# Planner rules for handing row sums to the Scalar engine and the cost assumed for narrow own-pair work, in a planned multi-engine DLRM tower

A Trainium2 kernel in raw Bass, reviewed for correctness before it was run.

## The reference

~~~python
import numpy as np
import jax
import jax.numpy as jnp
def _softmax(x, axis=-1):
    return jax.nn.softmax(x, axis=axis)
def _gelu(x):
    return jax.nn.gelu(x, approximate=True)
def _silu(x):
    return jax.nn.silu(x)
def _sigmoid(x):
    return jax.nn.sigmoid(x)
def _layernorm(x, axis=-1, eps=1e-05):
    m = jnp.mean(x, axis=axis, keepdims=True)
    v = jnp.var(x, axis=axis, keepdims=True)
    return (x - m) / jnp.sqrt(v + eps)
def _scatter_add(tgt, idx, src, axis=0):
    return tgt.at[idx].add(src)
def _segment_sum(src, seg, n):
    return jax.ops.segment_sum(src, seg, n)
kernel_name = 'mk_dlrm_tower_d1_rec_r8_09a21f'
def setup_inputs(seed: int=0):
    np.random.seed(seed)
    _w = jnp.asarray
    def _rec_inputs():
        import jax
        import jax.numpy as jnp
        _tk = jax.random.key(seed)
        dense_ctx = jax.random.normal(jax.random.fold_in(_tk, 190), (1024, 16), jnp.float32)
        ids = jnp.stack([jax.random.randint(jax.random.fold_in(_tk, 200 + f), (1024,), 0, v, jnp.int32) for f, v in enumerate([1000, 1000, 12500, 1250, 125000, 125000, 1000, 1250, 125000, 1000, 12500, 12500, 1000, 1250, 1250, 1250, 12500, 12500, 1250, 1000, 1250, 12500, 12500, 1000, 1250, 1250, 12500, 1000, 1000, 1000, 1000, 1000])], axis=1)
        tbl_0 = 0.05 * jax.random.normal(jax.random.fold_in(_tk, 500 + 0), (1000, 64), jnp.float32)
        tbl_1 = 0.05 * jax.random.normal(jax.random.fold_in(_tk, 500 + 1), (1000, 64), jnp.float32)
        tbl_2 = 0.05 * jax.random.normal(jax.random.fold_in(_tk, 500 + 2), (12500, 64), jnp.float32)
        tbl_3 = 0.05 * jax.random.normal(jax.random.fold_in(_tk, 500 + 3), (1250, 64), jnp.float32)
        tbl_4 = 0.05 * jax.random.normal(jax.random.fold_in(_tk, 500 + 4), (125000, 64), jnp.float32)
        tbl_5 = 0.05 * jax.random.normal(jax.random.fold_in(_tk, 500 + 5), (125000, 64), jnp.float32)
        tbl_6 = 0.05 * jax.random.normal(jax.random.fold_in(_tk, 500 + 6), (1000, 64), jnp.float32)
        tbl_7 = 0.05 * jax.random.normal(jax.random.fold_in(_tk, 500 + 7), (1250, 64), jnp.float32)
        tbl_8 = 0.05 * jax.random.normal(jax.random.fold_in(_tk, 500 + 8), (125000, 64), jnp.float32)
        tbl_9 = 0.05 * jax.random.normal(jax.random.fold_in(_tk, 500 + 9), (1000, 64), jnp.float32)
        tbl_10 = 0.05 * jax.random.normal(jax.random.fold_in(_tk, 500 + 10), (12500, 64), jnp.float32)
        tbl_11 = 0.05 * jax.random.normal(jax.random.fold_in(_tk, 500 + 11), (12500, 64), jnp.float32)
        tbl_12 = 0.05 * jax.random.normal(jax.random.fold_in(_tk, 500 + 12), (1000, 64), jnp.float32)
        tbl_13 = 0.05 * jax.random.normal(jax.random.fold_in(_tk, 500 + 13), (1250, 64), jnp.float32)
        tbl_14 = 0.05 * jax.random.normal(jax.random.fold_in(_tk, 500 + 14), (1250, 64), jnp.float32)
        tbl_15 = 0.05 * jax.random.normal(jax.random.fold_in(_tk, 500 + 15), (1250, 64), jnp.float32)
        tbl_16 = 0.05 * jax.random.normal(jax.random.fold_in(_tk, 500 + 16), (12500, 64), jnp.float32)
        tbl_17 = 0.05 * jax.random.normal(jax.random.fold_in(_tk, 500 + 17), (12500, 64), jnp.float32)
        tbl_18 = 0.05 * jax.random.normal(jax.random.fold_in(_tk, 500 + 18), (1250, 64), jnp.float32)
        tbl_19 = 0.05 * jax.random.normal(jax.random.fold_in(_tk, 500 + 19), (1000, 64), jnp.float32)
        tbl_20 = 0.05 * jax.random.normal(jax.random.fold_in(_tk, 500 + 20), (1250, 64), jnp.float32)
        tbl_21 = 0.05 * jax.random.normal(jax.random.fold_in(_tk, 500 + 21), (12500, 64), jnp.float32)
        tbl_22 = 0.05 * jax.random.normal(jax.random.fold_in(_tk, 500 + 22), (12500, 64), jnp.float32)
        tbl_23 = 0.05 * jax.random.normal(jax.random.fold_in(_tk, 500 + 23), (1000, 64), jnp.float32)
        tbl_24 = 0.05 * jax.random.normal(jax.random.fold_in(_tk, 500 + 24), (1250, 64), jnp.float32)
        tbl_25 = 0.05 * jax.random.normal(jax.random.fold_in(_tk, 500 + 25), (1250, 64), jnp.float32)
        tbl_26 = 0.05 * jax.random.normal(jax.random.fold_in(_tk, 500 + 26), (12500, 64), jnp.float32)
        tbl_27 = 0.05 * jax.random.normal(jax.random.fold_in(_tk, 500 + 27), (1000, 64), jnp.float32)
        tbl_28 = 0.05 * jax.random.normal(jax.random.fold_in(_tk, 500 + 28), (1000, 64), jnp.float32)
        tbl_29 = 0.05 * jax.random.normal(jax.random.fold_in(_tk, 500 + 29), (1000, 64), jnp.float32)
        tbl_30 = 0.05 * jax.random.normal(jax.random.fold_in(_tk, 500 + 30), (1000, 64), jnp.float32)
        tbl_31 = 0.05 * jax.random.normal(jax.random.fold_in(_tk, 500 + 31), (1000, 64), jnp.float32)
        _rk = jax.random.fold_in(_tk, 7)
        W_top1 = 0.0441942 * jax.random.normal(jax.random.fold_in(_tk, 801), (512, 512), jnp.float32)
        W_top2 = 0.0441942 * jax.random.normal(jax.random.fold_in(_tk, 802), (512, 256), jnp.float32)
        W_top3 = 0.0625 * jax.random.normal(jax.random.fold_in(_tk, 803), (256, 1), jnp.float32)
        b_top1 = jnp.zeros((512,), jnp.float32)
        b_top2 = jnp.zeros((256,), jnp.float32)
        return (dense_ctx, ids, tbl_0, tbl_1, tbl_2, tbl_3, tbl_4, tbl_5, tbl_6, tbl_7, tbl_8, tbl_9, tbl_10, tbl_11, tbl_12, tbl_13, tbl_14, tbl_15, tbl_16, tbl_17, tbl_18, tbl_19, tbl_20, tbl_21, tbl_22, tbl_23, tbl_24, tbl_25, tbl_26, tbl_27, tbl_28, tbl_29, tbl_30, tbl_31, W_top1, b_top1, W_top2, b_top2, W_top3)
    dense_ctx, ids, tbl_0, tbl_1, tbl_2, tbl_3, tbl_4, tbl_5, tbl_6, tbl_7, tbl_8, tbl_9, tbl_10, tbl_11, tbl_12, tbl_13, tbl_14, tbl_15, tbl_16, tbl_17, tbl_18, tbl_19, tbl_20, tbl_21, tbl_22, tbl_23, tbl_24, tbl_25, tbl_26, tbl_27, tbl_28, tbl_29, tbl_30, tbl_31, W_top1, b_top1, W_top2, b_top2, W_top3 = _rec_inputs()
    def _L0_rec_setup():
        import jax, jax.numpy as jnp
        import numpy as np
        key = jax.random.key(seed)
        k1, k2 = jax.random.split(key)
        B, F, D = (512, 32, 64)
        P = F * (F - 1) // 2
        x = jax.random.normal(k1, (B, F, D), dtype=jnp.float32)
        W = jax.random.normal(k2, (P, D, D), dtype=jnp.float32) * (1.0 / np.sqrt(D))
        return {'x': x, 'W': W}
    _L0_rec_all = _L0_rec_setup()
    _L0_rec_in = {k: v for k, v in _L0_rec_all.items() if k in ('W',)}
    del _L0_rec_all
    return {'dense_ctx': dense_ctx, 'ids': ids, 'tbl_0': tbl_0, 'tbl_1': tbl_1, 'tbl_2': tbl_2, 'tbl_3': tbl_3, 'tbl_4': tbl_4, 'tbl_5': tbl_5, 'tbl_6': tbl_6, 'tbl_7': tbl_7, 'tbl_8': tbl_8, 'tbl_9': tbl_9, 'tbl_10': tbl_10, 'tbl_11': tbl_11, 'tbl_12': tbl_12, 'tbl_13': tbl_13, 'tbl_14': tbl_14, 'tbl_15': tbl_15, 'tbl_16': tbl_16, 'tbl_17': tbl_17, 'tbl_18': tbl_18, 'tbl_19': tbl_19, 'tbl_20': tbl_20, 'tbl_21': tbl_21, 'tbl_22': tbl_22, 'tbl_23': tbl_23, 'tbl_24': tbl_24, 'tbl_25': tbl_25, 'tbl_26': tbl_26, 'tbl_27': tbl_27, 'tbl_28': tbl_28, 'tbl_29': tbl_29, 'tbl_30': tbl_30, 'tbl_31': tbl_31, 'W_top1': W_top1, 'b_top1': b_top1, 'W_top2': W_top2, 'b_top2': b_top2, 'W_top3': W_top3, 'L0_rec_W': _L0_rec_in['W']}
def reference(dense_ctx, ids, tbl_0, tbl_1, tbl_2, tbl_3, tbl_4, tbl_5, tbl_6, tbl_7, tbl_8, tbl_9, tbl_10, tbl_11, tbl_12, tbl_13, tbl_14, tbl_15, tbl_16, tbl_17, tbl_18, tbl_19, tbl_20, tbl_21, tbl_22, tbl_23, tbl_24, tbl_25, tbl_26, tbl_27, tbl_28, tbl_29, tbl_30, tbl_31, W_top1, b_top1, W_top2, b_top2, W_top3, L0_rec_W):
    import jax
    import jax.numpy as jnp
    def _L0_rec_ref(x, W):
        import jax, jax.numpy as jnp
        import numpy as np
        F = x.shape[1]
        idx_i, idx_j = np.triu_indices(F, k=1)
        xi = x[:, idx_i, :]
        xj = x[:, idx_j, :]
        left = jnp.einsum('bpd,pde->bpe', xi, W)
        out = jnp.sum(left * xj, axis=-1)
        return out
    e = jnp.stack([tbl_0[ids[:, 0]], tbl_1[ids[:, 1]], tbl_2[ids[:, 2]], tbl_3[ids[:, 3]], tbl_4[ids[:, 4]], tbl_5[ids[:, 5]], tbl_6[ids[:, 6]], tbl_7[ids[:, 7]], tbl_8[ids[:, 8]], tbl_9[ids[:, 9]], tbl_10[ids[:, 10]], tbl_11[ids[:, 11]], tbl_12[ids[:, 12]], tbl_13[ids[:, 13]], tbl_14[ids[:, 14]], tbl_15[ids[:, 15]], tbl_16[ids[:, 16]], tbl_17[ids[:, 17]], tbl_18[ids[:, 18]], tbl_19[ids[:, 19]], tbl_20[ids[:, 20]], tbl_21[ids[:, 21]], tbl_22[ids[:, 22]], tbl_23[ids[:, 23]], tbl_24[ids[:, 24]], tbl_25[ids[:, 25]], tbl_26[ids[:, 26]], tbl_27[ids[:, 27]], tbl_28[ids[:, 28]], tbl_29[ids[:, 29]], tbl_30[ids[:, 30]], tbl_31[ids[:, 31]]], axis=1)
    z = _L0_rec_ref(e, L0_rec_W)
    z = z.reshape(z.shape[0], -1)
    h = jnp.concatenate([z, dense_ctx], axis=1)
    h = jnp.maximum(h @ W_top1 + b_top1, 0.0)
    h = jnp.maximum(h @ W_top2 + b_top2, 0.0)
    y = h @ W_top3
    return y
_drawn_inputs = setup_inputs
def setup_inputs(seed=0):
    import zlib
    import numpy as np
    out = dict(_drawn_inputs(seed))
    spreads = {'b_top1': (0.0, 0.1), 'b_top2': (0.0, 0.1)}
    factors = {}
    for name, (base, spread) in spreads.items():
        noise = np.random.default_rng([zlib.crc32(name.encode()), seed]).standard_normal(out[name].shape)
        drawn = base * np.exp(spread * noise) if base else spread * noise
        out[name] = jnp.asarray(drawn.astype(out[name].dtype))
    for name, factor in factors.items():
        out[name] = (out[name] * factor).astype(out[name].dtype)
    return out
~~~

## The kernel before

This version passed the check below.

Parts that the change does not touch are left out, as marked.

~~~python
from contextlib import ExitStack
import numpy as np
import concourse.bass as bass
from concourse import mybir
ALU = mybir.AluOpType
ACT = mybir.ActivationFunctionType
AX = mybir.AxisListType
F32 = mybir.dt.float32
P = 128
B = 1024
F = 32
D = 64
FP = F // 2
BANK = 512
QB = 256
QUARTERS = B // QB
QT = QB // P
TILES = B // P
NPAIR = F * (F - 1) // 2
NCTX = 16
UNITS = [(0, 1), (1, 1), (2, 2), (4, 2), (6, 2)]
LAST = QUARTERS - 1
CHUNKS = 4
SUMS = 64
H1, H2 = 512, 256
MLP_SUMS = H1 // P + H2 // P + 1
RING = 3
LAG = 2
TURN = 4
COLUMN_PRODS = 6
ROW_PRODS = 5
BATCHES = {0: [1, 1, 1, 1, 1, 1, 1, 1, 2, 2, 2, 2], 1: [2, 2, 2, 2, 2, 2, 4]}
MLP_STAGES = [("zT", 0), ("layer1", 0), ("layer1", 1), ("layer1", 2), ("layer1", 3), ("layer2", 0), ("layer2", 1), ("layer3", 0)]
MLP_APART = 6
X_WAIT, MLP_WAIT, LATER = 14, 20, 2
WORK, NARROW, OWN, SUM, SET, TRANSPOSE, LAYER, SWITCH, RELOAD = 0.87, 1.2, 1.85, 0.215, 0.15, 0.12, 1.72, 0.1, 0.12
MULTIPLY, ROWSUM_DVE, ROWSUM_ACT, ROWSUM_POOL, COPY, RELU, SIGNAL = 1.23, 1.23, 3.9, 4.8, 0.6, 0.47, 0.12
GATHER, LANDING, W_FIRST, W_PAIR = 2.5, 9.5, 6.0, 0.1
ACT_SLACK, DVE_SLACK, MARGIN, NEAR, LAST_LEAD, POOL_AFTER = 1.5, 0.6, 1.0, 0.3, 0.04, 4.0
def first_pair(i):
    return sum(F - 1 - a for a in range(i))
def pair(i, j):
    return first_pair(i) + j - i - 1
def w_base(m):
    return sum(F - 2 * a for a in range(m))
W_COLUMNS = w_base(FP)
def row_chunks(m):
    return [] if m > 10 else {3: [12, 8], 2: [12, 7], 1: [12, 8], 0: [12, 7]}.get(m, [12])
def column_groups(m):
    return [k for k in range(m + 1, FP) if not any(c <= k < c + 4 for c in row_chunks(m))]
ROW_UNITS = [(m, c) for m in range(FP - 1, -1, -1) for c in row_chunks(m)]
def make_parts():
    parts, single = [], None
    for m in range(FP - 1, -1, -1):
        ks = column_groups(m)
        if m % 8 == 0:
            parts.append(m)
        if len(ks) % 2:
            if single is None:
                single = (m, ks[-1])
            else:
                parts.append((single, (m, ks[-1])))
                single = None
            ks = ks[:-1]
        parts += [((m, k), (m, k + 1)) for k in reversed(ks[::2])]
    return parts
PARTS = make_parts()
OWN_PARTS = [a for a, x in enumerate(PARTS) if isinstance(x, int)]
def make_work():
    columns, rows = [], []
    for u, (first, tiles) in enumerate(UNITS):
        if tiles == QT:
            columns += [("own" if a in OWN_PARTS else "columns", u, (a,)) for a in range(len(PARTS))]
        else:
            plain = [a for a in range(len(PARTS)) if a not in OWN_PARTS]
            columns += [("columns", u, (a, b)) for a, b in zip(plain[::2], plain[1::2])] + [("own", u, tuple(OWN_PARTS))]
        for m in range(FP - 1, -1, -1):
            rows += [("rows", u, first + t, m, c) for c in row_chunks(m) for t in range(tiles)]
    return columns, rows
def until(pieces):
    return [sum(x[1] <= u for x in pieces) for u in range(len(UNITS))]
def width(u):
    return P * UNITS[u][1]
def quarter(u):
    return UNITS[u][0] // QT
def last_unit(q):
    return max(u for u in range(len(UNITS)) if quarter(u) == q)
def before(u):
    return last_unit(quarter(u) - 2) if quarter(u) >= 2 else None
def least_field(x):
    if x[0] == "rows":
        return x[3]
    return min(m for a in x[2] for m in (fields_of(PARTS[a])))
def fields_of(part):
    return range(part, part + 8) if isinstance(part, int) else [m for m, k in part]
def z_row(v):
    return 32 * (v % 4) + 2 * (v % SUMS // 4)
def w1_rows():
    index = np.zeros((P, CHUNKS), np.int32)
    for a, part in enumerate(PARTS):
        if a in OWN_PARTS:
            for g in range(4):
                for r in (0, 1):
                    m = part + 2 * g + 1 - r
                    index[z_row(2 * a + g // 2) + r, g % 2] = pair(2 * m, 2 * m + 1)
            continue
        for half, (m, k) in enumerate(part):
            for odd in (0, 1):
                for j in (0, 1):
                    index[z_row(2 * a + odd) + j, half] = pair(2 * m + odd, 2 * k + j)
    of = np.zeros(2 * P, np.int32)
    for n, (m, c) in enumerate(ROW_UNITS):
        for odd in (0, 1):
            for j in range(8):
                of[16 * n + 8 * odd + j] = pair(2 * m + odd, 2 * c + j)
    of[2 * P - NCTX:] = NPAIR + np.arange(NCTX)
    index[:, 2:] = of.reshape(2, P).T
    return index
def make_batches():
    batches = []
    for u in range(len(UNITS)):
        m = FP
        for n in BATCHES.get(u, [2] * (FP // 2)):
            batches.append((u, list(range(m - 1, m - 1 - n, -1))))
            m -= n
    return batches
def make_sums(work):
    return [(w, p, o, 2 * a + o) for w, x in enumerate(work) if x[0] != "rows" for p, a in enumerate(x[2]) for o in (0, 1)]
class Order:
    def __init__(self):
        self.columns, self.rows = make_work()
        self.columns_until, self.rows_until = until(self.columns), until(self.rows)
        self.batches = make_batches()
        self.plan, self.work = [], []
        self.pe = self.dve = self.act = self.pool = self.bank = 0.0
        self.fill, self.held, self.x_work = None, False, 0
        self.end = []
        self.left = [0.0] * RING
        self.column_work, self.row_work, self.waiting = [], [], []
        self.row_end, self.sum_end, self.z_end = {}, {}, {}
        self.turns = self.batch = 0
        self.x_ready = {}
        self.mlp, self.stage, self.mlp_ready, self.mlp_work = 0, 0, 0.0, -99
        self.w_ready, t = {}, W_FIRST
        for m in range(FP - 1, -1, -1):
            t += (2 * (F - 1 - 2 * m) - 1) * W_PAIR
            self.w_ready[m] = t
    def unit_of(self, n):
        return self.columns[min(n, len(self.columns) - 1)][1]
    def done(self, u):
        return len(self.column_work) >= self.columns_until[u] and len(self.row_work) >= self.rows_until[u]
    def landed(self, u, m):
        first, tiles = UNITS[u]
        begin, v = GATHER * FP * first, before(u)
        if v is not None:
            if not self.done(v):
                return None
            begin = max(begin, max(e for e, x in zip(self.end, self.work) if x[1] <= v))
        return begin + GATHER * tiles * (FP - m) + LANDING
    def on_pe(self, what, begin, length):
        late = begin > self.pe + 0.01
        self.pe = max(begin, self.pe) + (SWITCH if what != self.fill else RELOAD if late else 0) + length
        self.fill = what
    def on_act(self, length):
        self.act = max(self.act, self.pe + SIGNAL) + length
        return self.act
    def by_act(self, n):
        self.act = max(self.act, self.end[self.row_work[n]] + SIGNAL) + ROWSUM_ACT
        self.row_end[n] = self.act
        self.plan += [("rowsum0", self.row_work[n]), ("rowsum1", self.row_work[n])]
    def by_dve(self, n):
        self.dve = max(self.dve, self.end[self.row_work[n]] + SIGNAL) + ROWSUM_DVE
        self.row_end[n] = self.dve
        self.plan.append(("rowsum", self.row_work[n]))
    def by_pool(self, n):
        self.pool = max(self.pool, self.end[self.row_work[n]] + SIGNAL) + ROWSUM_POOL
        self.row_end[n] = self.pool
        self.plan.append(("poolsum", self.row_work[n]))
    def sum_rows(self, now, limit):
        gathered = self.landed(len(UNITS) - 1, 0)
        while self.waiting:
            ready = self.end[self.row_work[self.waiting[0]]] + SIGNAL
            if max(self.act, ready) <= now + ACT_SLACK:
                self.by_act(self.waiting.pop(0))
            elif gathered is not None and max(self.pool, gathered - POOL_AFTER, ready) <= now + ACT_SLACK:
                self.by_pool(self.waiting.pop(0))
            elif max(self.dve, ready) + ROWSUM_DVE <= limit + DVE_SLACK:
                self.by_dve(self.waiting.pop(0))
            else:
                return
    def force_rows(self):
        n = self.waiting.pop(0)
        ready = self.end[self.row_work[n]] + SIGNAL
        (self.by_dve if max(self.dve, ready) + ROWSUM_DVE <= max(self.act, ready) + ROWSUM_ACT else self.by_act)(n)
    def x_candidate(self):
        if self.batch < len(self.batches) and not self.held:
            q, fields = self.batches[self.batch]
            rows = self.landed(q, fields[-1])
            if rows is not None:
                return max(rows, self.bank) + SIGNAL
        return None
    def sum_candidate(self):
        n = TURN * self.turns
        if n + TURN > len(self.column_work) or self.end[self.column_work[n + TURN - 1]] + SIGNAL > self.pe + NEAR:
            return None
        u = self.unit_of(n)
        return max(self.pe, self.z_end[u - 1] + SIGNAL) if u and n == self.columns_until[u - 1] else self.pe
    def mlp_candidate(self):
        q = self.mlp
        if q > LAST or q == LAST and self.stage:
            return None
        what, n = MLP_STAGES[self.stage]
        if what == "zT":
            rows = self.rows_until[last_unit(q)]
            if len(self.row_work) < rows or any(r < rows for r in self.waiting):
                return None
            ready = max(self.row_end[r] for r in range(rows))
        elif (what, n) == ("layer1", 0):
            if last_unit(q) not in self.z_end:
                return None
            ready = max(self.z_end[last_unit(q)], self.mlp_ready)
        else:
            ready = self.mlp_ready
        if n % 2 == 0 and what != "zT":
            if len(self.work) - self.mlp_work < MLP_APART:
                return None
            ready = max(ready, self.bank)
        return max(ready + SIGNAL + NEAR, self.pe)
    def column_candidate(self):
        n = len(self.column_work)
        if n == len(self.columns) or n >= COLUMN_PRODS and n - COLUMN_PRODS not in self.sum_end:
            return None
        x = self.columns[n]
        ready = self.x_ready.get((x[1], least_field(x)))
        if ready is None:
            return None
        ready = max(ready, self.left[len(self.work) % RING]) + SIGNAL
        return max([self.pe, ready] + [self.w_ready[m] for a in x[2] for m in fields_of(PARTS[a])])
    def row_candidate(self):
        n = len(self.row_work)
        if n == len(self.rows):
            return None
        u, m = self.rows[n][1], self.rows[n][3]
        if (u, m) not in self.x_ready or u > self.unit_of(len(self.column_work)) + 1:
            return None
        if quarter(u) - 2 >= self.mlp and self.stage == 0:
            return None
        ready = max(self.x_ready[u, m], self.left[len(self.work) % RING]) + SIGNAL
        if n >= ROW_PRODS:
            if n - ROW_PRODS not in self.row_end:
                return None
            ready = max(ready, self.row_end[n - ROW_PRODS] - WORK)
        return max(self.pe, ready, self.w_ready[m])
    def take_x(self, begin):
        q, fields = self.batches[self.batch]
        self.on_pe("x", begin, SET + UNITS[q][1] * len(fields) * TRANSPOSE)
        self.plan.append(("x", self.batch))
        self.bank = self.on_act(COPY)
        for m in fields:
            self.x_ready[q, m] = self.bank
        self.batch += 1
    def take_sum(self, begin):
        self.on_pe("sum", begin, 2 * TURN * SUM)
        for n in range(TURN * self.turns, TURN * (self.turns + 1)):
            self.plan.append(("sum", n))
            self.sum_end[n] = self.pe
        self.turns += 1
        u = self.unit_of(n)
        if n + 1 == self.columns_until[u]:
            self.z_end[u] = self.on_act(COPY)
    def take_mlp(self, begin):
        what, n = MLP_STAGES[self.stage]
        self.on_pe("x", begin, {"zT": SET + 4 * TRANSPOSE, "layer3": LAYER / 2}.get(what, LAYER))
        self.plan.append((what, self.mlp if what == "zT" else (self.mlp, n)))
        self.held = what not in ("zT", "layer3") and n % 2 == 0
        if not self.held:
            self.bank = self.mlp_ready = self.on_act(COPY if what in ("zT", "layer3") else 2 * RELU)
            self.mlp_work = len(self.work)
        else:
            self.mlp_ready = self.pe
        self.stage += 1
        if self.stage == len(MLP_STAGES):
            self.mlp, self.stage = self.mlp + 1, 0
    def take_work(self, x, begin):
        narrow = x[0] != "rows" and UNITS[x[1]][1] < QT
        length = (2 * OWN if narrow else OWN) if x[0] == "own" else NARROW if narrow else WORK
        self.on_pe(x[0] == "own", begin, length)
        self.sum_rows(max(begin, self.pe - length), self.pe + SIGNAL)
        w, n = len(self.work), len(self.row_work)
        begin = max(self.dve, self.pe + SIGNAL)
        if x[0] == "rows" and n >= ROW_PRODS:
            begin = max(begin, self.row_end[n - ROW_PRODS])
        self.dve = begin + (2 if x[0] == "own" else 1.1 if narrow else 1) * MULTIPLY
        self.work.append(x)
        self.end.append(self.dve)
        self.left[w % RING] = self.dve
        self.plan.append(("work", w))
        if x[0] == "rows":
            self.waiting.append(n)
            self.row_work.append(w)
        else:
            self.column_work.append(w)
    def next(self):
        found = {"x": self.x_candidate(), "sum": self.sum_candidate(), "mlp": self.mlp_candidate(),
                 "row": self.row_candidate(), "column": self.column_candidate()}
        found = {what: begin for what, begin in found.items() if begin is not None}
        if not found:
            if self.waiting:
                self.force_rows()
                return True
            return False
        delay = {what: begin + (MARGIN if what == "x" else 0) for what, begin in found.items()}
        soon = max(self.pe + NEAR / 2, min(delay.values()) + NEAR / 6)
        found = {what: begin for what, begin in found.items() if delay[what] <= soon}
        work = "row" in found or "column" in found
        if work and self.fill not in ("sum", "x"):
            if len(self.work) - self.x_work < X_WAIT and self.batches[self.batch % len(self.batches)][0] >= LATER:
                found.pop("x", None)
            if len(self.work) - self.mlp_work < MLP_WAIT:
                found.pop("mlp", None)
        if "x" in found:
            self.take_x(found["x"])
            self.x_work = len(self.work)
        elif "sum" in found:
            self.take_sum(found["sum"])
        elif "mlp" in found:
            self.take_mlp(found["mlp"])
        else:
            ahead = len(self.row_work) / len(self.rows) - len(self.column_work) / len(self.columns)
            lead = LAST_LEAD if len(self.row_work) >= self.rows_until[-2] else 0
            if "row" in found and ("column" not in found or ahead <= lead):
                self.take_work(self.rows[len(self.row_work)], found["row"])
            else:
                self.take_work(self.columns[len(self.column_work)], found["column"])
        return True
def make_plan():
    order = Order()
    while order.next():
        pass
    plan, last = order.plan, LAST
    if ("zT", last) not in plan:
        plan.append(("zT", last))
    plan.append(("early", last))
    plan += [("sum", n) for n in range(TURN * order.turns, len(order.columns))]
    plan += [("layer1", (last, n)) for n in range(4)] + [("layer2", (last, n)) for n in range(2)] + [("layer3", (last, 0))]
    own = min(w for w, x in enumerate(order.work) if x[0] == "own")
    for n in (0, 1):
        plan.insert(plan.index(("work", own - 3 * (2 - n))), ("wT", n))
    return plan, order.work, order.batches
def dlrm_tower(nc, dense_ctx, ids, tables, W, W1, b1, W2, b2, W3, w1_index, out):
    plan, work, batches = make_plan()
    ctx = ExitStack()
    with ctx:
        def sb(name, shape, dt=F32):
            return ctx.enter_context(nc.sbuf_tensor(name, shape, dt))
        def sem(name):
            return ctx.enter_context(nc.semaphore(name))
        ids_sb = sb("ids_sb", [P, TILES, F], mybir.dt.int32)
        w1_index_sb = sb("w1_index_sb", [P, CHUNKS], mybir.dt.int32)
        rows = sb("rows", [P, 2 * QT, F * D])
        w_sb = sb("w_sb", [P, W_COLUMNS, D])
        X = sb("X", [P, 2 * FP, QB])
        column_products = sb("column_products", [P, COLUMN_PRODS, 2, BANK])
        row_products = sb("row_products", [P, ROW_PRODS, 2, BANK])
        ident = sb("ident", [P, P])
        ones_window = sb("ones_window", [P, 62])
        z_nat = sb("z_nat", [P, 2 * QT, 2 * P])
        z = sb("z", [P, CHUNKS, QB])
        h1 = sb("h1", [P, H1 // P, QB])
        h2 = sb("h2", [P, H2 // P, QB])
        y = sb("y", [1, QB])
        w1_sb = sb("w1_sb", [P, CHUNKS, H1])
        w2_sb = sb("w2_sb", [P, H1 // P, H2])
        w3_sb = sb("w3_sb", [P, H2 // P])
        b1_sb = sb("b1_sb", [P, H1 // P])
        b2_sb = sb("b2_sb", [P, H2 // P])
        left = ctx.enter_context(nc.psum_tensor("left", [P, RING, 2, BANK], F32))
        turned = ctx.enter_context(nc.psum_tensor("turned", [P, BANK], F32))
        z_sum = ctx.enter_context(nc.psum_tensor("z_sum", [P, BANK], F32))
        ids_loaded = sem("ids_loaded")
        index_loaded = sem("index_loaded")
        context_loaded = [sem(f"context_loaded{b}") for b in (0, 1)]
        w1_loaded = sem("w1_loaded")
        mlp_loaded = sem("mlp_loaded")
        w_loaded = [sem(f"w_loaded{m}") for m in range(FP)]
        rows_gathered = [[sem(f"rows_gathered{u}_{m}") for m in range(FP)] for u in range(len(UNITS))]
        ident_zeroed = sem("ident_zeroed")
        ident_ready = sem("ident_ready")
        window_ready = sem("window_ready")
        transposed = sem("transposed")
        copied = sem("copied")
        projected = sem("projected")
        multiplied = sem("multiplied")
        dve_summed = sem("dve_summed")
        act_summed = sem("act_summed")
        pool_summed = sem("pool_summed")
        halved = sem("halved")
        summed = sem("summed")
        z_copied = sem("z_copied")
        layer_summed = sem("layer_summed")
        layer_copied = sem("layer_copied")
        y_stored = sem("y_stored")
        slot, freed = {}, []
        turn, turn_freed = {}, []
        copies = {}
        for what, n in plan:
            if what == "work":
                slot[what, n] = len(freed)
                freed.append((multiplied, n + 1))
            elif what in ("x", "zT", "wT"):
                turn[what, n] = len(turn_freed)
                copies[what, n] = len(copies) + 1
                turn_freed.append((copied, len(copies)))
            elif what == "early":
                for piece in (0, 1):
                    slot[what, piece] = len(freed)
                    freed.append((layer_copied, MLP_SUMS * n + 2 * piece + 2))
            elif (what, n) == ("layer2", (LAST, 0)):
                slot["layer2"] = len(freed)
                freed.append((layer_copied, MLP_SUMS * n[0] + 6))
            elif what in ("layer1", "layer2") and n[0] < LAST and n[1] % 2 == 0 or what == "layer3":
                turn[what, n] = len(turn_freed)
                turn_freed.append((layer_copied, MLP_SUMS * n[0] + {"layer1": n[1] + 2, "layer2": 6, "layer3": 7}[what]))
        def claim(eng, n):
            if n >= RING:
                eng.wait_ge(*freed[n - RING])
            return n % RING
        def claim_turned(eng, n):
            if n:
                eng.wait_ge(*turn_freed[n - 1])
        x_ready = {(q, m): copies["x", n] for n, (q, fields) in enumerate(batches) for m in fields}
        columns_before, rows_before = [], []
        for x in work:
            n = len(columns_before)
            columns_before.append(sum(a[0] != "rows" for a in work[:n]))
            rows_before.append(sum(a[0] == "rows" for a in work[:n]))
        row_work = [w for w, x in enumerate(work) if x[0] == "rows"]
        column_work = [w for w, x in enumerate(work) if x[0] != "rows"]
        columns_until, rows_until = until([work[w] for w in column_work]), until([work[w] for w in row_work])
        sums = make_sums(work)
        sums_until = [sum(a <= w for a, p, o, v in sums) for w in column_work]
        dve_sums = [n for what, n in plan if what == "rowsum"]
        act_sums = [n for what, n in plan if what == "rowsum1"]
        pool_sums = [n for what, n in plan if what == "poolsum"]
        work_until = [max(w + 1 for w, x in enumerate(work) if x[1] <= u) for u in range(len(UNITS))]
        def wait_row_sums(eng, n):
            last = row_work[n - 1]
            for by, pieces in ((dve_summed, dve_sums), (act_summed, act_sums), (pool_summed, pool_sums)):
                done = sum(w <= last for w in pieces)
                if done:
                    eng.wait_ge(by, done)
        def z_nat_free(eng, u):
            if before(u) is not None:
                eng.wait_ge(transposed, copies["zT", quarter(before(u))])
        def place(u):
            first, tiles = UNITS[u]
            column = first % QT * P
            return quarter(u) % 2 * FP, slice(column, column + P * tiles)
        block = ctx.enter_context(nc.Block())
        @block.sync
        def _(sp):
            sp.dma_start(ids_sb[:, :, :], ids.rearrange("(t p) f -> p t f", p=P)).then_inc(ids_loaded, 16)
            for m in range(FP - 1, -1, -1):
                for i in (2 * m, 2 * m + 1):
                    if i < F - 1:
                        a, pairs, odd = first_pair(i), F - 1 - i, i % 2
                        column = w_base(m) + 1 + odd
                        sp.dma_start(w_sb[D * odd:D * odd + D, column:column + pairs, :],
                                     W[a:a + pairs].rearrange("p d e -> d p e")).then_inc(w_loaded[m], 16)
                if m == FP // 2:
                    sp.dma_start(w1_index_sb[:, :], w1_index).then_inc(index_loaded, 16)
            context = dense_ctx.rearrange("(q t p) f -> q p t f", p=P, t=QT)
            for q in (0, 1):
                sp.dma_start(z_nat[:, QT * q:QT * (q + 1), 2 * P - NCTX:], context[q]).then_inc(context_loaded[q], 16)
            sp.dma_start(w2_sb[:, :, :], W2.rearrange("(c p) n -> p c n", p=P)).then_inc(mlp_loaded, 16)
            with nc.allow_non_contiguous_dma(reason="a few hundred words"):
# ... lines 477 to 487 left out
        def _(pool):
# ... lines 489 to 493 left out
            for u, (first, tiles) in enumerate(UNITS):
                if before(u) is not None:
                    pool.wait_ge(multiplied, work_until[before(u)])
                if u == 2:
# ... lines 498 to 529 left out
        def _(dve):
# ... lines 531 to 534 left out
            def multiply(w):
                dve.wait_ge(projected, w + 1)
                x, s = work[w], slot["work", w] % RING
                if x[0] != "rows":
# ... lines 539 to 543 left out
                    for p, part in enumerate(PARTS[a] for a in x[2]):
                        columns = slice(2 * span * p, 2 * span * (p + 1))
                        to, of = column_products[:, a % COLUMN_PRODS, :, columns], left[:, s, :, columns]
                        if x[0] == "own":
                            for r in (0, 1):
                                rows_of, n = slice(D * r, D * r + D), base + part + 1 - r
                                by = X[rows_of, n:n + 7:2, of_batch]
                                if p == 0 and len(x[2]) == 1:
                                    ins = nc.vector.tensor_tensor(to[rows_of].rearrange("p o (g b) -> p (o g) b", b=span),
                                                                  of[rows_of].rearrange("p o (g b) -> p (o g) b", b=span),
# ... lines 554 to 559 left out
                        else:
                            (m, k), (m2, k2) = part
                            n = base + k
                            if k == k2 and len(x[2]) == 1:
                                ins = nc.vector.tensor_tensor(to.rearrange("p o (g b) -> p (o g) b", b=span),
                                                              of.rearrange("p o (g b) -> p (o g) b", b=span),
# ... lines 566 to 601 left out
        @block.scalar
        def _(act):
            def copy_x(n):
                u, fields = batches[n]
                act.wait_ge(transposed, copies["x", n])
                if before(u) is not None:
                    act.wait_ge(multiplied, work_until[before(u)])
                base, of_batch = place(u)
                a, b = fields[-1], fields[0] + 1
                ins = nc.scalar.activation(X[:, base + a:base + b, of_batch],
                                           turned[:, 0:width(u) * (b - a)].rearrange("p (k b) -> p k b", b=width(u)), ACT.Copy)
                ins.then_inc(copied, 1)
            def copy_wT(n):
                act.wait_ge(transposed, copies["wT", n])
                for i, m in enumerate(range(15 - 8 * n, 7 - 8 * n, -2)):
                    ins = nc.scalar.activation(w_sb[D:P, w_base(m) + 1, :], turned[0:D, D * i:D * (i + 1)], ACT.Copy)
                ins.then_inc(copied, 1)
            def row_sum(w, o):
                x, n = work[w], rows_before[w]
                act.wait_ge(multiplied, w + 1)
                z_nat_free(act, x[1])
                for j in range(8):
                    tile, column = x[2] % (2 * QT), 16 * ROW_UNITS.index(x[3:5]) + 8 * o + j
# ... lines 625 to 628 left out
            def z_free(q):
                if q:
                    act.wait_ge(layer_summed, MLP_SUMS * (q - 1) + H1 // P)
            def copy_z_sum(u):
                act.wait_ge(summed, SUMS * (u + 1))
                z_free(quarter(u))
                base, of_batch = place(u)
                nc.scalar.activation(z[:, 0:2, of_batch], z_sum[:, 0:2 * width(u)].rearrange("p (c b) -> p c b", b=width(u)),
                                     ACT.Copy).then_inc(z_copied, 1)
            def copy_zT(q):
                act.wait_ge(transposed, copies["zT", q])
                z_free(q)
                nc.scalar.activation(z[:, 2:4, :], turned[:, :].rearrange("p (c b) -> p c b", b=QB),
                                     ACT.Copy).then_inc(copied, 1)
            def relu(what, q, n):
                act.wait_ge(mlp_loaded, 64)
                if what == "layer1":
                    bank = left[:, slot["early", n // 2] % RING, n % 2, 0:QB] if q == QUARTERS - 1 else turned[:, n % 2 * QB:n % 2 * QB + QB]
# ... lines 647 to 650 left out
                if q < QUARTERS - 1:
                    sums += 1 - n % 2
                act.wait_ge(layer_summed, MLP_SUMS * q + sums)
                nc.scalar.activation(to[:, n, :], bank, ACT.Relu, bias=bias[:, n:n + 1]).then_inc(layer_copied, 1)
            for what, n in plan:
# ... lines 656 to 659 left out
                elif what in ("rowsum0", "rowsum1"):
                    row_sum(n, what == "rowsum1")
                elif what == "sum" and n + 1 in columns_until:
                    copy_z_sum(columns_until.index(n + 1))
                elif what == "zT":
                    copy_zT(n)
                elif what in ("layer1", "layer2") and n[1] % 2:
                    relu(what, n[0], n[1] - 1)
                    relu(what, *n)
                elif what == "layer3":
                    act.wait_ge(layer_summed, MLP_SUMS * (n[0] + 1))
                    if n[0]:
                        act.wait_ge(y_stored, 16 * n[0])
                    nc.scalar.activation(y[:, :], turned[0:1, 0:QB], ACT.Copy).then_inc(layer_copied, 1)
        @block.tensor
        def _(pe):
            def transpose_x(n):
                u, fields = batches[n]
                first, tiles = UNITS[u]
                if n == 0:
                    pe.wait_ge(ident_ready, 1)
                for m in fields:
                    pe.wait_ge(rows_gathered[u][m], 16 * 2 * tiles)
                claim_turned(pe, turn["x", n])
                for m in fields:
                    for t in range(tiles):
                        column = width(u) * (m - fields[-1]) + P * t
                        ins = nc.tensor.transpose(turned[:, column:column + P],
                                                  rows[:, (first + t) % (2 * QT), 2 * D * m:2 * D * (m + 1)], ident[:, :])
# ... lines 689 to 707 left out
            def project(w):
                x = work[w]
                s, (base, of_batch), span = claim(pe, slot["work", w]), place(x[1]), width(x[1])
                pe.wait_ge(copied, x_ready[x[1], least_field(x)])
                if before(x[1]) is None:
                    for m in [x[3]] if x[0] == "rows" else sorted({m for a in x[2] for m in fields_of(PARTS[a])}):
                        pe.wait_ge(w_loaded[m], 32 if m < FP - 1 else 16)
# ... lines 715 to 737 left out
            def reduce(n):
                u = work[column_work[n]][1]
                begin, span = 0 if n == 0 else sums_until[n - 1], width(u)
                if n == 0:
                    pe.wait_ge(window_ready, 3)
                pe.wait_ge(multiplied, column_work[n] + 1)
                if begin == SUMS * u and u:
                    pe.wait_ge(z_copied, u)
                for i in range(begin, sums_until[n]):
                    w, p, o, v = sums[i]
                    r, t = v % 4, v // 4
# ... lines 749 to 752 left out
            def layer1(q, n, chunks, begins, ends):
# ... lines 754 to 758 left out
                if q == QUARTERS - 1:
                    use = slot["early", n // 2]
                    bank = left[:, claim(pe, use) if begins and n % 2 == 0 else use % RING, n % 2, 0:QB]
                else:
                    if n % 2 == 0:
                        claim_turned(pe, turn["layer1", (q, n)])
                    bank = turned[:, n % 2 * QB:n % 2 * QB + QB]
                for c in chunks:
                    ins = nc.tensor.matmul(bank, w1_sb[:, c, n * P:(n + 1) * P], z[:, c, :],
                                           start=(begins and c == chunks[0]), stop=(ends and c == chunks[-1]))
                if ends:
                    ins.then_inc(layer_summed, 1)
            def layer2(q, n):
                if n and q == QUARTERS - 1:
                    return
                halves = (0, 1) if q == QUARTERS - 1 else (n,)
# ... lines 775 to 797 left out
            for what, n in plan:
# ... lines 799 to 808 left out
                elif what == "early":
                    for i in range(H1 // P):
                        layer1(n, i, [2, 3], True, False)
                elif what == "layer1":
                    layer1(*n, *(([0, 1], False, True) if n[0] == LAST else ([2, 3, 0, 1], True, True)))
                elif what == "layer2":
                    layer2(*n)
                elif what == "layer3":
                    layer3(n[0])
def kernel(**inputs):
    import concourse.bacc as _bacc
    from concourse.bass_utils import run_bass_kernel_spmd as _run
    nc = _bacc.Bacc("TRN2", target_bir_lowering=False, num_devices=1)
    arrays = {}
    def given(name, a):
        a = np.ascontiguousarray(a)
        arrays[f"in_{name}_dram"] = a
        return nc.dram_tensor(f"in_{name}_dram", a.shape, mybir.dt.from_np(a.dtype), kind="ExternalInput").ap()
# ... lines 827 to 830 left out
    out = nc.dram_tensor("out_0_dram", (B, 1), F32, kind="ExternalOutput").ap()
# ... lines 832 to 835 left out
~~~

## The change

The kernel builds one plan from a small cost model, and every compute engine walks that plan in order. The change makes the planner keep a row sum off the Scalar engine when the copy of the next transposed X batch is expected while that sum would still be running. The Pool or Vector engine may take the sum instead, or it waits, so the copy that feeds the matmuls starts on time. The assumed TensorE time of a narrow own-pair piece is also lowered from twice `OWN` to 1.3 times.

~~~diff
--- before.py
+++ after.py
@@ -175,13 +175,19 @@
     def by_pool(self, n):
         self.pool = max(self.pool, self.end[self.row_work[n]] + SIGNAL) + ROWSUM_POOL
         self.row_end[n] = self.pool
         self.plan.append(("poolsum", self.row_work[n]))
+    def copy_expected(self, begin):
+        if self.batch == len(self.batches):
+            return False
+        u, fields = self.batches[self.batch]
+        landed = self.landed(u, fields[-1])
+        return landed is not None and begin < landed + SIGNAL < begin + ROWSUM_ACT
     def sum_rows(self, now, limit):
         gathered = self.landed(len(UNITS) - 1, 0)
         while self.waiting:
             ready = self.end[self.row_work[self.waiting[0]]] + SIGNAL
-            if max(self.act, ready) <= now + ACT_SLACK:
+            if max(self.act, ready) <= now + ACT_SLACK and not self.copy_expected(max(self.act, ready)):
                 self.by_act(self.waiting.pop(0))
             elif gathered is not None and max(self.pool, gathered - POOL_AFTER, ready) <= now + ACT_SLACK:
                 self.by_pool(self.waiting.pop(0))
             elif max(self.dve, ready) + ROWSUM_DVE <= limit + DVE_SLACK:
@@ -282,9 +288,9 @@
         if self.stage == len(MLP_STAGES):
             self.mlp, self.stage = self.mlp + 1, 0
     def take_work(self, x, begin):
         narrow = x[0] != "rows" and UNITS[x[1]][1] < QT
-        length = (2 * OWN if narrow else OWN) if x[0] == "own" else NARROW if narrow else WORK
+        length = (1.3 * OWN if narrow else OWN) if x[0] == "own" else NARROW if narrow else WORK
         self.on_pe(x[0] == "own", begin, length)
         self.sum_rows(max(begin, self.pe - length), self.pe + SIGNAL)
         w, n = len(self.work), len(self.row_work)
         begin = max(self.dve, self.pe + SIGNAL)
~~~

## The check

The check is the build for the chip, then a run in the instruction-level simulator with its race detector on. The run must end, and the outputs must be finite and agree with the reference within bounds. The ways it can end:

A. it passes
B. a data race: two accesses to the same memory (SBUF, PSUM or DRAM) that nothing orders, a PSUM bank conflict among them
C. a semaphore race: a wait that different increments can meet, or an increment or clear that is not ordered with a wait and can change what the wait sees
D. deadlock or hang: instructions wait on each other for ever, whether the build finds the cycle, the simulator stops, or the run times out
E. NaN or inf turns up in an output or on the way
F. wrong values: finite, but they differ from the reference by more than the check allows
G. a read of memory that was never written or still holds another tile's data, or an access out of bounds
H. the build refuses the kernel: no space, an operand or instruction that the hardware rules do not allow, or a check of the builder such as low-precision accumulation
I. the chip stops the program with an error

## The review, before the run

Only `Order` changes. No emitted instruction, shape, dtype or semaphore formula is edited. The edit can reorder the plan and move row sums between engines, so the question is whether the waits derived from the plan hold for another legal plan.

**The new function.** `landed` may return None, and `landed is not None` guards it. The end of `batches` is guarded too. `take_work` calls `sum_rows` before appending to `work` and `end`, so the two lists match in length when `landed` zips them.

**Planner progress.** When the Scalar engine is refused, the sum goes to Pool or DVE, or stays in `waiting`. A stalled row makes `row_candidate` return None, while X and column candidates go on. If nothing is left, `force_rows` takes the first sum in `waiting` without consulting the new test. In units 0 and 1 the landings are 2.5 or 5 µs apart (10 before the last batch of unit 1) against a window of 3.9, so the Scalar engine takes few sums there. DVE takes them when PE idles. This costs time only.

**Row product ring (5).** Row n is planned only when `n - ROW_PRODS` is in `row_end`, so its sum is earlier in the plan. `waiting` is popped from the front, so each engine sums in rising w. `wait_row_sums` counts pieces with `w <= last` per engine, which holds for any split.

**Pool.** Its condition is unchanged. It needs `gathered`, hence `done(2)`, so the last gather's `multiplied` wait refers to planned work. No cycle.

**`turned`.** X is refused while `held`, so nothing claims the bank between the two halves of a layer pair. The two `wT` entries go 6 and 3 works before the first own piece. That piece is column 15 of unit 0, before MLP 0 can start, so the insertion cannot split a pair.

**`left`, `column_products`, `z_sum`.** Slot claims, `sum_end` and `z_copied` all refer to earlier plan entries.

**`z_nat`.** Rows of quarter q should follow zT(q-2). The test `quarter(u) - 2 >= self.mlp and self.stage == 0` would let unit 4 rows through if MLP 0 were still mid-stage. Those rows start near work 186 and MLP 0 starts near work 62, so about 120 works would have to pass first.

**Least trusted: MLP progress.** Two conditions are not enforced:
- `copy_z_sum` waits in `z_free` for layer 1 of the previous quarter, but `sum_candidate` does not check that it is planned.
- MLP 2 must be finished when work runs out, or have only layer 3 left with its gap of `MLP_APART` works complete, because otherwise `len(self.work) - self.mlp_work < MLP_APART` ends by returning None for ever. A missing layer 3 would leave `layer_summed` short and hang the end.

A full unit has 32 column and 30 row pieces, 62 works and 8 sum turns. Even at one MLP stage per sum turn, layer 1 is planned about 32 works after zT, well before the next unit's final sum. All eight stages then take about 56 works, which is close to 62.

The hard minimum is four gaps of 6, or 24 works. Unit 4's early fields carry little work (no rows for m > 10), so PE idles there. With no work ready, the `MLP_WAIT` filter does not apply and stages go faster. Rows are balanced against columns by `ahead`, and at most about five sums lag, so zT(2) should not slip far. The edit shifts modelled times by a few microseconds, which should fit this slack, but no line proves it.

**Races and semaphores.** X, z, h1 and y keep their value-based waits. `multiplied`, `copied`, `transposed` and `layer_summed` each appear to be raised by one engine only, in plan order. A moved row sum stays covered by `multiplied`, `z_nat_free` and `wait_row_sums`.

**Numerics.** Moving sums between engines changes only rounding or the order of fp32 additions. Memory, operands and layouts are those of the version that passed.

Chances: A 88%, B 2%, C 1%, D 6%, E 0.5%, F 1%, G 0.5%, H 0.5%, I 0.5%.

Forecast: A

## The result

The version deadlocked.

~~~text
DeadlockException: Deadlock detected!
simulate(): machine quiescent with 14 timeline(s) still parked — deadlock:
  core 0 I-1821: parked on SemWait { wait: SyncWait { sync_type: semaphore, id: 207, ant_name: Some("projected"), wait_mode: sem_ge_imm, wait_value: Some(169), wait_reg: None }, receive_overhead_ns: 11 }
  core 0 I-2827: parked on SemWait { wait: SyncWait { sync_type: semaphore, id: 215, ant_name: Some("layer_summed"), wait_mode: sem_ge_imm, wait_value: Some(11), wait_reg: None }, receive_overhead_ns: 8 }
  core 0 I-2829: parked on DeviceAcquire { device: Engine { engine: Activation, component: WAIT_STAGE }, role: OTHER, parts: DeviceParts { mask: 65535, mode: 0 } }
  core 0 I-5273: parked on DeviceAcquire { device: Engine { engine: PE, component: WAIT_STAGE }, role: OTHER, parts: DeviceParts { mask: 65535, mode: 0 } }
  core 0 I-5273: parked on SemWait { wait: SyncWait { sync_type: semaphore, id: 216, ant_name: Some("layer_copied"), wait_mode: sem_ge_imm, wait_value: Some(9), wait_reg: None }, receive_overhead_ns: 29 }
  core 0 I-5274: parked on DeviceAcquire { device: Engine { engine: PE, component: WAIT_STAGE }, role: OTHER, parts: DeviceParts { mask: 65535, mode: 0 } }
  core 0 I-5275: parked on DeviceAcquire { device: Engine { engine: PE, component: WAIT_STAGE }, role: OTHER, parts: DeviceParts { mask: 65535, mode: 0 } }
  core 0 I-5276: parked on DeviceAcquire { device: Engine { engine: PE, component: WAIT_STAGE }, role: OTHER, parts: DeviceParts { mask: 65535, mode: 0 } }
  core 0 I-5278: parked on DeviceAcquire { device: Engine { engine: PE, component: WAIT_STAGE }, role: OTHER, parts: DeviceParts { mask: 65535, mode: 0 } }
  core 0 I-894: parked on SemWait { wait: SyncWait { sync_type: semaphore, id: 208, ant_name: Some("multiplied"), wait_mode: sem_ge_imm, wait_value: Some(187), wait_reg: None }, receive_overhead_ns: 8 }
  core 0 I-95: parked on SemWait { wait: SyncWait { sync_type: semaphore, id: 216, ant_name: Some("layer_copied"), wait_mode: sem_ge_imm, wait_value: Some(14), wait_reg: None }, receive_overhead_ns: 0 }
  Core 0: PE waits for ACT, ACT waits for PE.
  Core 0: PE is stuck at I-5273 (Matmult, kernel.py:693): layer_copied (Sem216) is 7 and must be >= 9. ACT I-2830 (Activation, kernel.py:660) would add 1, but comes 2 instructions after I-2827, where ACT is stuck; 19 more instructions would add to it.
[cut]
~~~

## The repair

A later version passed the same check. Against the failing version:

~~~diff
--- before.py
+++ after.py
@@ -175,19 +175,19 @@
     def by_pool(self, n):
         self.pool = max(self.pool, self.end[self.row_work[n]] + SIGNAL) + ROWSUM_POOL
         self.row_end[n] = self.pool
         self.plan.append(("poolsum", self.row_work[n]))
     def copy_expected(self, begin):
         if self.batch == len(self.batches):
             return False
         u, fields = self.batches[self.batch]
         landed = self.landed(u, fields[-1])
-        return landed is not None and begin < landed + SIGNAL < begin + ROWSUM_ACT
+        return u < LATER and begin < landed + SIGNAL < begin + ROWSUM_ACT
     def sum_rows(self, now, limit):
         gathered = self.landed(len(UNITS) - 1, 0)
         while self.waiting:
             ready = self.end[self.row_work[self.waiting[0]]] + SIGNAL
             if max(self.act, ready) <= now + ACT_SLACK and not self.copy_expected(max(self.act, ready)):
                 self.by_act(self.waiting.pop(0))
             elif gathered is not None and max(self.pool, gathered - POOL_AFTER, ready) <= now + ACT_SLACK:
                 self.by_pool(self.waiting.pop(0))
             elif max(self.dve, ready) + ROWSUM_DVE <= limit + DVE_SLACK:
~~~

## Why

The cycle can be read from the message. `MLP_SUMS` is 4 + 2 + 1 = 7, so `layer_copied` at 7 means that the MLP of quarter 0 is complete and no relu of quarter 1 has run.

**TensorE order.** I-5273 is at kernel.py:693. With the six added lines allowed for, that is the `nc.tensor.transpose(turned[...])` of `transpose_x`. Its wait for 9 comes from `claim_turned`: the previous holder of `turned` is layer1 (1, 0), freed at 7 + 0 + 2. An X batch is refused while `held`, so the order is layer1 (1, 0), layer1 (1, 1), this X batch, then layer1 (1, 2) and (1, 3).

**ScalarE order.** I-2827 waits for `layer_summed` 11. `z_free(2)` gives 7·1 + 4 = 11. Unit 3 is the only unit of quarter 2, and zT(2) cannot be planned before MLP 1 ends, so this is `copy_z_sum(3)`. Two instructions later stands I-2830, the next one to add to `layer_copied`, so the relu of (1, 0). A relu that itself waited for 11 is excluded, because layer1 (1, 2) needs that relu and the earlier version would have hung as well.

So TensorE at the X batch waits for relus that stand behind `copy_z_sum(3)` on ScalarE. That copy waits for layer1 (1, 3), which stands behind the X batch on TensorE. Without the X batch, layer1 (1, 2) would claim `turned` with the same wait for 9.

**Why the plan had this order.** The sum that ends unit 3 was planned before layer1 (1, 1). `sum_candidate` never asks whether layer 1 of the previous quarter is planned. VectorE is parked on `projected` 169, so at most 168 works were projected. All 96 columns through unit 3 lie among them, which leaves at most 72 rows where an even mix would have 90. zT(1) needs 60 rows planned and summed, so a lag in the rows can hold it back.

The changed line lets rows lag. A sum refused to ScalarE that neither Pool nor VectorE takes stays in `waiting`, and once `n - ROW_PRODS` has no `row_end`, `row_candidate` returns None while columns and sum turns go on. The `ahead` test does not help, since it only chooses when a row candidate exists. `force_rows` runs only when nothing else is found.

By reading, the refusal can also outlast the landing. `begin` is `max(self.act, ready)`, which stays fixed for one waiting sum while ScalarE is given nothing, and `landed` stays fixed until the batch is taken. For units from `LATER` on, the planner itself may postpone that batch through `X_WAIT`.

**The repair.** `u < LATER` limits the refusal to X batches of units 0 and 1. For those `before(u)` is None, so `landed` is never None and dropping that test is harmless. Sums planned while later batches are next go to ScalarE under the old rule. `1.3 * OWN` stays in the passing version, so it is not sufficient for the fault; the refusal with the old `2 * OWN` was not run.

The plan depends on constants only, so this cures the deadlock for this plan. The gap in `sum_candidate` remains, and another set of costs could open it again. A test there that layer 1 of the previous quarter is planned would address the unguarded wait (not run).

Not settled: which sums were refused, and at what modelled times, since the plan is not printed.

## On a chip

It would hang on a chip too: the engines' streams and the semaphore values are fixed, and neither side can go on, whatever the timing. The Trainium skill's page "Debugging Trainium Hangs" lists an unsatisfiable set of semaphore waits among the causes of kernel hangs; the cycle itself rests on the code and the tool message.

## The review in hindsight

The review found the gap: "`copy_z_sum` waits in `z_free` for layer 1 of the previous quarter, but `sum_candidate` does not check that it is planned." It then closed it with averages and chose A.

The wrong step is "Even at one MLP stage per sum turn, layer 1 is planned about 32 works after zT, well before the next unit's final sum." This assumes that zT comes near the start of the next unit. The support offered was "Rows are balanced against columns by `ahead`, and at most about five sums lag, so zT(2) should not slip far."

The code shows otherwise. `ahead` is consulted only when a row candidate exists, and `row_candidate` returns None when the product five back has no sum. The limit of five holds unsummed rows, not the distance between rows and columns. Columns may run on to the end of unit 3 while `mlp_candidate` returns None for zT(1) over missing or unsummed rows.

The earlier verdict on refused sums, "This costs time only.", was reached from units 0 and 1. The later units, where `X_WAIT` can postpone the batch and `begin` does not advance with time, were not traced.

## What to carry to other kernels

When a planner fixes the order on several in-order engines, list every semaphore wait in the emitted code and find the planner test that puts its producer first. A wait that only the cost model keeps in order can deadlock after a change of cost or preference, though no emitted instruction was edited. When a change may refuse work to one engine, trace what goes on being planned meanwhile: here columns and their sums could advance while rows fell behind. A balance rule that chooses between two candidates does not bound the gap when one of them is absent.
